# A change to a kernel

A Trainium2 kernel in raw Bass. Each change is traced through the code before it is run; then its result is given, and at the end why.

## The inputs

From the reference program:

~~~python
kernel_name = 'mk_gps_d2_gnn_r16_a26f34'
~~~

The reference program's inputs, by name, type and shape:

~~~text
x: float32 [3125, 256]
src: int32 [100000]
dst: int32 [100000]
edge_weight: float32 [100000]
L0_gnn_W_self: float32 [256, 256]
L0_gnn_W_neighbor: float32 [256, 256]
L0_gnn_bias: float32 [256]
L0_mix_W_qkv: float32 [256, 768]
L0_mix_b_qkv: float32 [768]
L0_mix_W_out: float32 [256, 256]
L0_mix_b_out: float32 [256]
L0_ffn_W1: float32 [256, 1024]
L0_ffn_b1: float32 [1024]
L0_ffn_Wg: float32 [1024, 8]
L0_ffn_bg: float32 [8]
L0_ffn_Wd: float32 [8, 1024, 256]
L0_ffn_bd: float32 [8, 256]
L1_gnn_weight: float32 [256, 256]
L1_gnn_bias: float32 [256]
L1_mix_Wq: float32 [256, 256]
L1_mix_bq: float32 [256]
L1_mix_Wk: float32 [256, 256]
L1_mix_bk: float32 [256]
L1_mix_Wv: float32 [256, 256]
L1_mix_bv: float32 [256]
L1_mix_Wo: float32 [256, 256]
L1_mix_bo: float32 [256]
L1_mix_W1: float32 [256, 1024]
L1_mix_b1: float32 [1024]
L1_mix_W2: float32 [1024, 256]
L1_mix_b2: float32 [256]
L1_mix_ln1_g: float32 [256]
L1_mix_ln1_b: float32 [256]
L1_mix_ln2_g: float32 [256]
L1_mix_ln2_b: float32 [256]
L1_ffn_Wg: float32 [256, 8]
L1_ffn_bg: float32 [8]
L1_ffn_W1: float32 [8, 256, 512]
L1_ffn_b1: float32 [8, 512]
L1_ffn_W2: float32 [8, 512, 256]
L1_ffn_b2: float32 [8, 256]
~~~

## The kernel

This version passes the check below. Parts that the changes do not touch are left out, as marked.

~~~python
import math
from contextlib import ExitStack
import concourse.bass as bass
from concourse import mybir
F32 = mybir.dt.float32
BF16 = mybir.dt.bfloat16
I32 = mybir.dt.int32
ALU = mybir.AluOpType
ACT = mybir.ActivationFunctionType
AX = mybir.AxisListType
N, E, D = 3125, 100000, 256
B = 125
NB = N // B
KC = D // 128
NT = E // B
TR, TC = 100, NT // 100
GS, GR = 8, 4
CH = GS * GR
NTP = NT + CH + 1
MAXT = NT - CH + 1
# ... lines 21 to 28 left out
NS = NB // G
HALVES = ((0, 3 * B), (3 * B, G * B))
PT = 2 * B
MAXP = -(-N // PT)
CAP = N + PT
# ... lines 34 to 41 stand in the diff
    eng.sem_clear(sem)
class Chain:
    def __init__(self, eng, sem):
        self.eng, self.sem, self.n = eng, sem, 0
# ... lines 46 to 49 left out
    def restart(self):
        if self.n:
            self.eng.sem_clear(self.sem)
        self.n = 0
def program(nc, a, out):
    ctx = ExitStack()
    with ctx:
        def sb(name, shape, dt=F32):
            return ctx.enter_context(nc.sbuf_tensor(name, shape, dt))
        def sem(name):
            return ctx.enter_context(nc.semaphore(name))
        def pair(name):
            return [sem(name + "0"), sem(name + "1")]
        banks = [ctx.enter_context(nc.psum_tensor(f"bank{i}", [128, 512], F32)) for i in range(8)]
        ps_agg, ps_kv = banks[0], banks[7]
# ... lines 65 to 70 left out
        agg_rows1 = nc.dram_tensor("agg_rows1", (N, D + 1), F32).ap()
# ... lines 72 to 80 left out
        base = sb("base", [B, NB])
        base_col = sb("base_col", [NB, 1])
        ones = sb("ones", [128, B])
# ... lines 84 to 90 left out
        dst_f = sb("dst_f", [B, NTP])
        w_f = sb("w_f", [B, NTP])
        src_i = sb("src_i", [B, NTP], I32)
        lo_tab = sb("lo_tab", [1, NB], I32)
        tail_n = sb("tail_n", [1, NB], I32)
        cum_tab = sb("cum_tab", [1, NB + 1], I32)
# ... lines 97 to 99 left out
        idx_tail = sb("idx_tail", [B, 1], I32)
        dst_cur = sb("dst_cur", [B, CH])
        w_cur = sb("w_cur", [B, CH])
        dst_tail = sb("dst_tail", [B, 1])
        w_tail = sb("w_tail", [B, 1])
        xg = sb("xg", [B, CH + 1, D + 1])
        oh = sb("oh", [B, CH + 1, B])
# ... lines 107 to 114 left out
        p_cur = sb("p_cur", [B, G])
# ... lines 116 to 148 left out
        def cut(at, n, parts=B):
# ... lines 150 to 166 left out
        y_big = xg[0:B, 0:NB, 0:D]
# ... lines 168 to 183 left out
        def scratch(rows, at, n):
            return xg[0:rows, at:at + n, :].rearrange("p a b -> p (a b)")
        e_i32 = [scratch(TR, 4 * i, 4)[:, 0:TC * B].bitcast(I32) for i in range(2)]
        e_f32 = [scratch(TR, 8 + 4 * i, 4)[:, 0:TC * B] for i in range(3)]
        dig_lo, dig_hi = (cut(2560 + i * (NT // 2), NT // 2).bitcast(BF16) for i in range(2))
        oh_lo = [cut(2560 + NT + i * (DT * B // 2), DT * B // 2).bitcast(BF16)
# ... lines 190 to 193 left out
        src_lo, src_hi = cut(2560 + NT, NT), cut(2560 + 2 * NT, NT)
        range_t = scratch(NB, 0, 16)
        t_min, t_max, t_msk, t_val, t_iot = (range_t[:, NT * i:NT * i + NT] for i in range(5))
# ... lines 197 to 209 left out
            sem(n) for n in ("gather_buffer_clear", "w_prep", "w_prep_ps", "w_prep2", "setup_done"))
        xg_full = [sem(f"rows_full{k}") for k in range(GR)]
        xg_free = [sem(f"rows_free{k}") for k in range(GR)]
# ... lines 213 to 220 stand in the diff
        h_act, h_dve, h_free = pair("hidden_ps_full"), pair("proj_ps_full"), pair("hidden_ps_free")
        y_dve, y_free = pair("y_ps_full"), pair("y_ps_free")
        ps_full = sem("ps_stage_full")
# ... lines 224 to 253 left out
        def rows(ap, s):
            return ap[ds(s * (G * B), G * B), :].rearrange("(i p) d -> p i d", p=B)
# ... lines 256 to 261 left out
        def pair_rows(ap, e, t):
            if isinstance(t, int):
                return ap[t * PT + e * CAP:t * PT + e * CAP + PT, :].rearrange("(i p) d -> p i d", p=B)
            return ap[ds(t * PT + e * CAP, PT), :].rearrange("(i p) d -> p i d", p=B)
        def loads(layer, e):
            return 16 * (2, 3)[layer] * (e // 2 + 1) + 16 * 2 * (E0 // 2) * layer
# ... lines 268 to 270 left out
        block = ctx.enter_context(nc.Block())
        @block.sync
        def _(sp):
# ... lines 274 to 276 left out
            def sorted_rows(layer):
                sp.wait_ge(routes_full, layer + 1)
# ... lines 279 to 282 left out
                sp.wait_ge(tails_stored, 16 * E0 * (layer + 1))
                sp.wait_ge((rowx_free, fout_free)[layer], 16)
                sp.wait_ge(scattered, 16 * (NB * (1, 3)[layer] + 1))
# ... lines 286 to 320 left out
            sp.dma_start(lo_tab[:, :], block_lo.rearrange("b o -> o b")).then_inc(blk_loaded, 16)
            sp.dma_start(tail_n[:, :], block_n.rearrange("b o -> o b")).then_inc(blk_loaded, 16)
# ... lines 323 to 331 left out
            with sp.Fori(0, NS) as s:
                take(sp, xa_used)
                sp.dma_start(x1, rows(a["x"], s)).then_inc(xa_in, 16)
                sp.dma_start(y, rows(feat0, s)).then_inc(xa_in, 16)
                take(sp, rowa_full)
                sp.dma_start(rows(rows_a, s), row_a).then_inc(rowa_free, 16)
# ... lines 338 to 343 left out
            with sp.Fori(0, NS) as s:
                take(sp, rowa_used)
                sp.dma_start(row_a, rows(rows_a, s)).then_inc(rowa_in, 16)
                take(sp, aggs_ready)
                sp.dma_start(agg_s[:, :, 0:D], rows(agg_rows0, s)).then_inc(rowa_in, 16)
                take(sp, rowx_full)
                sp.dma_start(rows(rows_x, s), x1).then_inc(rowx_free, 16)
            sorted_rows(0)
            for s in range(NS):
                sp.wait_ge(msg_full, s + 1)
                sp.dma_start(rows(feat1, s), msg[s % 2]).then_inc(msg_stored[s % 2], 16)
# ... lines 355 to 364 left out
            with sp.Fori(0, NS) as s:
                take(sp, q_full)
                sp.dma_start(rows(rows_b[:, 2 * D:3 * D], s), q1).then_inc(q_free, 16)
# ... lines 368 to 371 left out
            def nodes_in(s):
                take(sp, rowb_used)
                sp.dma_start(row_b, rows(rows_b, s)).then_inc(rowb_in, 16)
            def aggregates_in(s):
                take(sp, aggs_ready)
                take(sp, aggs_used)
                sp.dma_start(agg_s[:, :, :], rows(agg_rows1, s)).then_inc(aggs_in, 16)
            def result_out(s):
                take(sp, fout_full)
                sp.dma_start(rows(rows_x, s), f_out).then_inc(fout_free, 16)
# ... lines 382 to 389 left out
            def sum_step(s, j):
                if not (isinstance(s, int) and s < 2):
                    take(sp, sum_full[j])
                    sp.dma_start(rows(out, s - 2), sums[j][3]).then_inc(sum_free[j], 16)
                sp.dma_start(sums[j][0], rows(rows_x, s)).then_inc(sum_in[j], 16)
# ... lines 395 to 397 left out
            with sp.Fori(1, NS // 2) as p:
# ... lines 399 to 401 left out
            for j, s in ((1, NS - 2), (0, NS - 1)):
                take(sp, sum_full[j])
                sp.dma_start(rows(out, s), sums[j][3]).then_inc(sum_free[j], 16)
            for j in range(2):
                sp.wait_ge(sum_free[j], 16)
        @block.gpsimd
        def _(pool):
# ... lines 409 to 412 left out
            pool.memset(ones[:, :], 1.0)
            pool.memset(zeros[:, :], 0.0)
            pool.iota(next_col[:, :], [[1, 1]], base=1, channel_multiplier=1, allow_small_or_imprecise_dtypes=True)
            pool.iota(region[:, :], [[CAP, E0]], base=0, channel_multiplier=0, allow_small_or_imprecise_dtypes=True)
            pool.iota(pair_at[:, :], [[PT, MAXP]], base=0, channel_multiplier=0, allow_small_or_imprecise_dtypes=True)
            chain(pool.affine_select(out=ident[:, :], in_=ident[:, :], compare_op=ALU.not_equal, fill=1.0,
                                     base=0, pattern=[[-1, 128]], channel_multiplier=1))
            pool.iota(iota[:, :], [[1, B]], base=0, channel_multiplier=0, allow_small_or_imprecise_dtypes=True)
            pool.iota(base[:, :], [[B, NB]], base=0, channel_multiplier=0, allow_small_or_imprecise_dtypes=True)
            chain(pool.iota(base_col[:, :], [[1, 1]], base=0, channel_multiplier=B, allow_small_or_imprecise_dtypes=True))
            pool.memset(dst_f[:, NT:], -1.0)
            pool.memset(w_f[:, NT:], 0.0)
            chain(pool.memset(src_i[:, NT:], 0))
            chain.restart()
# ... lines 427 to 429 left out
            pool.iota(t_iot, [[1, NT]], base=0, channel_multiplier=0,
                      allow_small_or_imprecise_dtypes=True).then_inc(tile_iota, 1)
            take(pool, xg_clear)
            chain(pool.memset(xg[:, :, D:D + 1], 1.0))
            chain.restart()
            pool.wait_ge(feat0_stored, 80)
            pool.wait_ge(blk_loaded, 32)
            def indices(g):
                lo = pool.value_load(lo_tab[0:1, g % NB:g % NB + 1], min_val=0, max_val=NT - 1)
# ... lines 439 to 445 stand in the diff
                    take(pool, xg_free[k])
                    if k == GR - 1 and g + 1 < 2 * NB:
                        indices(g + 1)
                    for s in range(GS * k, GS * k + GS):
# ... lines 450 to 460 stand in the diff
                        bass.IndirectOffsetOnAxis(ap=idx_tail[:, 0:1], axis=0)).then_inc(tail_full, 16)
            def expert_w(layer, e):
                if layer or e >= 2:
                    take(pool, w_free[e % 2])
                full = w_full[e % 2]
                if layer == 0:
# ... lines 467 to 479 left out
            def collect(s, j, dsts):
                take(pool, got_used[j])
                n = len(dsts)
                chain(pool.tensor_copy(pos_get[j][:, 0:n, :], pos_tab[:, 0:n, ds(s * G, G)]))
                chain.restart()
# ... lines 485 to 510 left out
                pool.wait_ge(msg_stored[j], 16 * ((NS + 1 - j) // 2))
            for b in range(NB):
                gather(1, b, feat1)
                if b == NS:
                    for e in range(2):
                        expert_w(1, e)
                if b >= NS + AP + 1 and (b - NS - 1) % AP == 0:
                    scatter(2, row_a[:, :, D:2 * D])
            scatter(2, row_a[:, :, D:2 * D])
            for e in range(2, E1):
                expert_w(1, e)
            take(pool, sorted_done)
            with pool.Fori(0, NS // 2) as p:
# ... lines 524 to 526 left out
        @block.tensor
        def _(pe):
            def mm(o, w, r, first, last, check=True):
                return pe.matmul(o, w, r, start=first, stop=last, skip_group_check=not check)
            def zero(ps, cols, start, stop):
                return mm(ps[:, 0:cols], zero_w[:, :], zero_r[:, 0:cols], start, stop, False)
            def turn(ps, at, src, n=B):
                return pe.transpose(ps[:, at:at + n], src, ident[0:n, 0:n])
            def turn_rows(*srcs):
                for i in range(G):
                    take(pe, t_free[i % 2])
# ... lines 538 to 542 left out
                pe.wait_ge(t_full, i + 1)
                if i == G - 1:
                    pe.sem_clear(t_full)
# ... lines 546 to 552 stand in the diff
                if g >= 2:
                    pe.wait_ge(edge_ps_free, g - 1)
                ps = ps_h[g % 2]
# ... lines 556 to 567 left out
            for r in range(KC):
                for c in range(KC):
                    mm(ps_y[1][:, D * r:D * r + D], t4f[:, 128 * (KC * r + c):128 * (KC * r + c) + 128],
                       wo[:, c, :], c == 0, c == KC - 1)
            for c in range(KC):
# ... lines 573 to 599 stand in the diff
                    for t in range(DT):
                        last = mm(ps_kv[0:B, 0:NB], oh_lo[j][:, :, t], oh_hi[j][:, :, t], False, False, False)
                    last.then_inc(deg_free[j], 1)
            def hidden(w):
                for j in range(w.shape[2] // 128):
                    for half, (lo, hi) in enumerate(HALVES):
                        take(pe, h_free[half])
                        for c in range(KC):
                            last = mm(ps_h[half][:, 0:hi - lo], w[:, c, 128 * j:128 * j + 128], t4[:, c, lo:hi],
                                      c == 0, c == KC - 1)
                        last.then_inc(h_act[half], 1)
            def gates(lhs, n):
                take(pe, t_free[0])
                for i in range(G):
                    for j in range(n):
                        last = mm(ps_t[0][0:B, 8 * i:8 * i + 8], lhs(j, i), wg[:, j, :], j == 0, j == n - 1)
                last.then_inc(ps_full, 1)
            def ranks():
                take(pe, v_full)
                take(pe, t_free[0])
                for i in range(G):
                    o = ps_t[0][0:B, E0 * i:E0 * i + E0]
                    mm(o, upper[:, :], gate[:, i, :], True, i == 0)
                    for j in range(i):
                        mm(o, ones[0:B, :], gate[:, j, :], False, j == i - 1)
                for i in range(G):
                    last = mm(ps_t[0][0:B, E0 * G:E0 * G + E0], ones[0:B, :], gate[:, i, :], i == 0, i == G - 1)
                last.then_inc(ps_full, 1)
            def experts(layer, w1, w2, n):
                def turn_pair():
                    take(pe, xin_full, 16)
                    take(pe, t_free[0])
# ... lines 632 to 635 left out
                pe.wait_ge(routes_full, layer + 1)
                turn_pair()
                for e in range(E0):
                    trips = pe.value_load(pair_tab[0:1, e:e + 1], min_val=1, max_val=MAXP)
                    pe.wait_ge(w_full[e % 2], loads(layer, e))
                    with pe.Fori(0, trips):
                        take(pe, t_full)
                        for j in range(n):
                            take(pe, h_free[j % 2])
                            for c in range(KC):
                                last = mm(ps_h[j % 2][:, 0:PT], w1(e)[:, c, 128 * j:128 * j + 128], t4[:, c, 0:PT],
# ... lines 647 to 688 left out
            zero(ps_kv, 512, False, True).then_inc(sums_full, 1)
# ... lines 690 to 705 left out
            def layer0(s, more):
                def agg(i):
                    if i < more:
                        aggregate(s * AB + AA * NS + i, D, 0, 0)
                    if more:
                        degrees()
# ... lines 712 to 714 left out
                for i in range(G):
                    turned(i)
                    take(pe, y_free[i % 2])
                    for k, w in enumerate((wn, wn, kvo, kvo)):
                        last = mm(ps_y[i % 2][0:B, 0:D], at(k, i), w[:, k % 2, :], k == 0, k == 3)
                    last.then_inc(y_dve[i % 2], 1)
                agg(1)
# ... lines 722 to 725 left out
                hidden(w_h)
                agg(2)
                take(pe, ht_full[0])
                gates(lambda j, i: ht[:, j, B * i:B * i + B], J0)
                agg(3)
                ranks()
                if more:
                    degrees()
            def project1(s):
                pe.wait_ge(nodes_full, s + 1)
                turn_rows(n_big[:, G * s:G * s + G, :])
                for i in range(G):
                    turned(i)
                    take(pe, h_free[i % 2])
                    for c in range(KC):
                        last = mm(ps_h[i % 2][0:B, :], at(c, i), wqkv1[:, c, 0:512], c == 0, c == 1)
                    last.then_inc(h_dve[i % 2], 1)
                    take(pe, y_free[i % 2])
                    for c in range(KC):
                        last = mm(ps_y[i % 2][0:B, 0:D], at(c, i), wqkv1[:, c, 512:768], c == 0, c == 1)
                    last.then_inc(y_dve[i % 2], 1)
                aggregate(s, D + 1, 1, total)
                take(pe, phi_full)
                for i in range(G):
                    for c in range(KC):
                        last = mm(ps_kv[:, 129 * c:129 * c + 129], ek[:, i, D + 128 * c:D + 128 * c + 128], v1[:, i, c, :],
                                  False, False, False)
                last.then_inc(k4_used, 1)
            with pe.Fori(0, NS - 2) as s:
# ... lines 755 to 757 left out
            zero(ps_kv, NB, False, True).then_inc(deg_ps_full, 1)
            experts(0, lambda e: w_h, lambda e: wd_sb[e % 2], J0)
            zero(ps_kv, 258, True, False)
            total = pe.value_load(cum_tab[0:1, NB:NB + 1], min_val=NB, max_val=MAXT * NB)
            for s in range(NS):
# ... lines 763 to 773 stand in the diff
                    turned(i)
                    take(pe, h_free[i % 2])
# ... lines 776 to 782 stand in the diff
                    turned(i)
                    take(pe, y_free[i % 2])
# ... lines 785 to 807 stand in the diff
                    turned(i)
                    take(pe, y_free[i % 2])
# ... lines 810 to 826 stand in the diff
            chain = Chain(act, act_s)
            def copy_turned(n):
                for i in range(G):
# ... lines 830 to 832 left out
                    act.sem_inc(t_free[i % 2], 1)
                    act.sem_inc(t_full, 1)
                chain.restart()
# ... lines 836 to 841 left out
            def units(slot, n, b, func):
                for j in range(n):
                    for half, (lo, hi) in enumerate(HALVES):
                        take(act, h_act[half])
                        last = act.activation(ht[:, slot + j, lo:hi], ps_h[half][:, 0:hi - lo], func, bias=b(j))
                        if j < n - 1 or half == 0:
                            last.then_inc(h_free[half], 1)
                chain(last)
                act.sem_inc(h_free[1], 1)
                act.sem_inc(ht_full[slot // 4], 1)
                chain.restart()
            def keep_aggregate(b, ap):
                cols = ap.shape[1]
                take(act, agg_full)
                take(act, aggt_free, 16)
                chain(act.activation(agg_t[:, 0:cols], ps_agg[0:B, 0:cols], ACT.Copy))
                act.sem_inc(agg_free, 1)
                act.dma_start(ap[ds(b * B, B), :], agg_t[:, 0:cols]).then_inc(aggt_free, 16)
                chain.restart()
            def step_ready():
                take(act, aggt_free, 16)
                act.sem_inc(aggt_free, 16)
                act.sem_inc(aggs_ready, 1)
            def experts(layer, n, b):
                def copy_pair():
# ... lines 867 to 870 left out
                    act.sem_inc(t_free[0], 1)
                    act.sem_inc(t_full, 1)
                act.wait_ge(routes_full, layer + 1)
# ... lines 874 to 876 left out
                for e in range(E0):
                    trips = act.value_load(pair_tab[0:1, e:e + 1], min_val=1, max_val=MAXP)
                    first = act.value_load(before_tab[0:1, e:e + 1], min_val=e, max_val=ALLP - E0 + e)
                    with act.Fori(0, trips) as t:
                        for j in range(n):
                            take(act, h_act[j % 2])
                            last = act.activation(ht[:, j, 0:PT], ps_h[j % 2][:, 0:PT], ACT.Gelu, bias=b(e, j))
                            if j < n - 1:
                                last.then_inc(h_free[j % 2], 1)
                        chain(last)
                        act.sem_inc(ht_full[0], 1)
                        act.sem_inc(h_free[(n - 1) % 2], 1)
                        copy_pair()
                        take(act, yout_full)
                        pair = nc.s_assert_within(act.snap(first + t), 0, ALLP - 1,
                                                  skip_runtime_bounds_check_because="ALLP pairs hold all rows")
# ... lines 893 to 897 left out
            with act.Fori(0, NS) as s:
# ... lines 899 to 910 left out
                chain.restart()
                take(act, act_in)
                act.activation(ek[:, :, D:2 * D], ek[:, :, 0:D], ACT.Square).then_inc(k4_full, 1)
                for i in range(AA):
                    keep_aggregate(s * AA + i, agg_rows0)
            step_ready()
            root(st2[:, 0:2])
            act.wait_ge(l_b1, 16)
            def layer0(s, more):
                def agg(i):
                    if i < more:
                        keep_aggregate(s * AB + AA * NS + i, agg_rows0)
                agg(0)
                copy_turned(4)
                root(sd[:, :])
                agg(1)
                if more == AB:
                    step_ready()
                copy_turned(2)
                units(0, J0, lambda j: b1_col[:, j:j + 1], ACT.Gelu)
                agg(2)
                exp(lt[:, :, :])
                agg(3)
                if 0 < more < AB:
                    step_ready()
            def project1(s):
# ... lines 937 to 941 left out
                keep_aggregate(s, agg_rows1)
            with act.Fori(0, NS - 2) as s:
# ... lines 944 to 946 left out
            root(inv_out[:, :])
            experts(0, J0, lambda e, j: b1_col[:, j:j + 1])
            with act.Fori(0, NS):
                root(sd[:, :])
            with act.Fori(0, NS) as s:
# ... lines 952 to 987 stand in the diff
            chain = Chain(dve, dve_s)
            ts, tt, stt = dve.tensor_scalar, dve.tensor_tensor, dve.scalar_tensor_tensor
            def root():
# ... lines 991 to 1009 left out
            def norm(dst, src, g=None, beta=None):
                norm_sums(src)
                norm_rows(dst, src, g, beta)
            def norm_rows(dst, src, g=None, beta=None):
                chain(ts(sd[:, :], mv[:, :, 1], LN_EPS, None, ALU.add))
                root()
                chain(dve.reciprocal(rs[:, :], sd[:, :]))
                for i in range(G):
                    last = ts(dst[:, i, :], src[:, i, :], mv[:, i, 0:1], rs[:, i:i + 1], ALU.subtract, ALU.mult)
                chain(last)
                if g is not None:
# ... lines 1021 to 1023 left out
            ts(upper[:, :], iota[0:B, :], next_col[:, 0:1], None, ALU.is_ge)
# ... lines 1025 to 1064 left out
            chain(ts(t_msk, t_max, base_col[:, 0:1], None, ALU.is_ge))
            chain(ts(t_min, t_min, base_col[:, 0:1], float(B), ALU.subtract, ALU.is_lt))
# ... lines 1067 to 1069 left out
            chain(ts(t_msk, t_msk, -10000.0, 10000.0, ALU.mult, ALU.add))
            chain(tt(t_val, t_val, t_msk, ALU.add))
            chain(dve.tensor_reduce(blk[:, 0:1], t_val, AX.X, ALU.min))
            chain(ts(blk[:, 2:3], blk[:, 0:1], 9000.0, None, ALU.is_lt))
            chain(tt(blk[:, 0:1], blk[:, 0:1], blk[:, 2:3], ALU.mult))
            chain(tt(blk[:, 1:2], blk[:, 1:2], blk[:, 0:1], ALU.subtract))
            chain(ts(blk[:, 1:2], blk[:, 1:2], 1.0 - CH, 1.0, ALU.add, ALU.max))
            chain(dve.tensor_copy(blk_i[:, 0:2], blk[:, 0:2]))
            dve.sem_inc(blk_full, 1)
            chain.restart()
# ... lines 1080 to 1082 left out
            chain(dve.tensor_copy(n_f[:, :], tail_n[:, :]))
            chain(dve.tensor_tensor_scan(cum_f[:, 1:NB + 1], ones[0:1, 0:NB], n_f[:, :], 0.0, ALU.mult, ALU.add))
            chain(dve.tensor_copy(cum_tab[:, :], cum_f[:, :]))
# ... lines 1086 to 1090 left out
            chain(ts(st4, st4, 1.0 / D, None, ALU.mult))
            chain(tt(wq4, wq4, st4.unsqueeze(3).to_broadcast([128, KC, 2, D]), ALU.subtract))
            bq2 = bias0[:, 0:512].rearrange("p (h n) -> p h n", h=2)
            chain(dve.tensor_reduce(st[:, 0, 0:2], bq2, AX.X, ALU.add))
            chain(ts(st[:, 0, 0:2], st[:, 0, 0:2], 1.0 / D, None, ALU.mult))
            chain(tt(bq2, bq2, st[:, 0, 0:2].unsqueeze(2).to_broadcast([B, 2, D]), ALU.subtract))
            take(dve, w_prep_ps)
            for c in range(KC):
                ts(bv_rows[:, c, :], ones[:, :], b1_col[:, c:c + 1], None, ALU.mult)
# ... lines 1100 to 1105 left out
            chain(tt(bias0[:, 3 * D:], bias0[:, 3 * D:], b_tmp, ALU.add))
            chain.restart()
            chain(dve.memset(st2[:, :], 0.0))
# ... lines 1109 to 1121 stand in the diff
                            last = ts(oh[:, s, :], iota[:, :], dst_cur[:, s:s + 1], w_cur[:, s:s + 1],
                                      ALU.is_equal, ALU.mult)
                        else:
                            last = ts(oh[:, s, :], iota[:, :], dst_cur[:, s:s + 1], None, ALU.is_equal)
                    last.then_inc(oh_full[k], 1)
                chain.restart()
            def tails(b, weighted):
                lo = dve.value_load(lo_tab[0:1, ds(b, 1)], min_val=0, max_val=NT - 1)
                n = dve.value_load(tail_n[0:1, ds(b, 1)], min_val=1, max_val=MAXT)
                chain.restart()
# ... lines 1132 to 1138 stand in the diff
                    if weighted:
                        ts(oh[:, CH, :], iota[:, :], dst_tail[:, 0:1], w_tail[:, 0:1],
                           ALU.is_equal, ALU.mult).then_inc(tail_oh_full, 1)
                    else:
                        ts(oh[:, CH, :], iota[:, :], dst_tail[:, 0:1], None, ALU.is_equal).then_inc(tail_oh_full, 1)
                    chain.restart()
# ... lines 1145 to 1153 left out
            with dve.Fori(0, NS) as s:
                take(dve, xa_in, 32)
                dve.sem_inc(v_full, 1)
                onehots(s * AA, True)
                for i in range(G):
                    take(dve, h_dve[i % 2])
                    tt(row_b[:, i, 0:512], ps_h[i % 2][0:B, :], bias0[:, 0:512], ALU.add).then_inc(h_free[i % 2], 1)
# ... lines 1161 to 1165 left out
                    if i < G - 1:
                        last.then_inc(y_free[i % 2], 1)
                chain(last)
                dve.sem_inc(y_free[0], 1)
                dve.sem_inc(act_in, 1)
                chain(tt(row_a[:, :, 0:D], row_a[:, :, 0:D], x1, ALU.add))
                tails(s * AA, True)
                take(dve, act_out)
                chain(ts(st[:, 4:6, :], st[:, 0:2, :], 1e-7, None, ALU.add))
                chain(dve.reciprocal(st[:, 6:8, :], st[:, 4:6, :]))
                chain(tt(st[:, 8, :], st[:, 6, :], st[:, 3, :], ALU.mult))
                chain(ts(st[:, 9, :], st[:, 8, :], 1e-12, None, ALU.max))
                chain(dve.reciprocal(st[:, 10, :], st[:, 9, :]))
                chain(tt(st[:, 11, :], st[:, 10, :], st[:, 6, :], ALU.mult))
                for i in range(G):
                    last = ts(ek[:, i, 0:D], row_b[:, i, D:2 * D], st[:, 7, i:i + 1], None, ALU.mult)
# ... lines 1182 to 1190 left out
                dve.sem_inc(t_free[0], 1)
# ... lines 1192 to 1207 left out
            dve.sem_inc(y_free[0], 1)
# ... lines 1209 to 1211 left out
            dve.sem_inc(y_free[1], 1)
# ... lines 1213 to 1234 left out
            def positions(s, masks):
# ... lines 1236 to 1239 left out
                dve.sem_inc(t_free[0], 1)
# ... lines 1241 to 1271 left out
            def experts(layer):
                for e in range(E0):
                    trips = dve.value_load(pair_tab[0:1, e:e + 1], min_val=1, max_val=MAXP)
                    dve.wait_ge(w_full[e % 2], loads(layer, e))
                    chain.restart()
                    with dve.Fori(0, trips):
                        take(dve, yout_free, 16)
                        for i in range(2):
                            take(dve, y_dve[i])
                            last = tt(y_out[:, i, :], ps_y[i][0:B, 0:D], be[:, e % 2, :], ALU.add)
                            if i == 0:
                                last.then_inc(y_free[0], 1)
                        chain(last)
                        dve.sem_inc(y_free[1], 1)
# ... lines 1286 to 1291 left out
            def layer0(s, more):
                def hots(i):
                    if 0 < i < more or i == AB == more:
                        onehots(s * AB + AA * NS + i, True)
                    if 0 < i < more:
                        tails(s * AB + AA * NS + i, True)
# ... lines 1298 to 1313 left out
                dve.wait_ge(scattered, landed if isinstance(s, int) else dve.snap(landed))
# ... lines 1315 to 1323 left out
                dve.sem_inc(t_free[0], 1)
# ... lines 1325 to 1342 left out
            def nodes1(s):
                at = slice(G * s, G * s + G)
# ... lines 1345 to 1351 left out
                norm(n, h)
# ... lines 1353 to 1355 left out
                iv = inv_out[:, at].unsqueeze(2).to_broadcast([B, G, D])
                chain(tt(msg[s % 2], n, iv, ALU.mult))
                dve.sem_inc(msg_full, 1)
                chain.restart()
            def project1(s):
                take(dve, k4_used)
                dve.memset(v1[:, :, :, 128:129], 1.0)
                for i in range(G):
                    take(dve, h_dve[i % 2])
                    tt(row_a[:, i, :], ps_h[i % 2][0:B, :], bias1[:, 0:512], ALU.add).then_inc(h_free[i % 2], 1)
# ... lines 1366 to 1368 left out
                    if i < G - 1:
                        last.then_inc(y_free[i % 2], 1)
                chain(last)
                dve.sem_inc(y_free[0], 1)
                for n in (1, 0):
                    chain(ts(ek[:, :, D * n:D * n + D], row_a[:, :, D * n:D * n + D], 0.0, None, ALU.min))
# ... lines 1375 to 1384 left out
                chain.restart()
                tails(s, False)
                onehots(s + 1, False)
            onehots(AA * NS, True)
            with dve.Fori(0, NS - 2) as s:
                layer0(s, AB)
            layer0(NS - 2, AB - 1)
            layer0(NS - 1, 0)
            take(dve, deg_ps_full)
            chain(ts(inv_out[:, :], ps_kv[0:B, 0:NB], 1.0, None, ALU.max))
# ... lines 1395 to 1405 stand in the diff
            with dve.Fori(0, NS) as s:
                project1(s)
            take(dve, k4_used)
# ... lines 1409 to 1414 left out
            for h in range(4):
                p = slice(DH * h, DH * h + DH)
                kv = ps_kv[p, 0:258].rearrange("p (c n) -> p c n", c=KC)
                dve.tensor_copy(kvd[p, :, DH * h:DH * h + DH], kv[:, :, DH * h:DH * h + DH])
                last = dve.tensor_copy(kvd[p, :, 128 + h:129 + h], kv[:, :, 128:129])
            chain(last)
# ... lines 1421 to 1437 stand in the diff
                    chain(ts(lt[:, i, :].rearrange("p (c h) -> p c h", c=KC), num[:, :, 128:132], 1e-6, None, ALU.add))
                    chain(dve.reciprocal(lt[:, i, :], lt[:, i, :]))
                    for c in range(KC):
                        last = tt(y[:, i, 128 * c:128 * c + 128].rearrange("p (h n) -> p h n", h=4),
                                  num[:, c, 0:128].rearrange("p (h n) -> p h n", h=4),
                                  lt[:, i, 4 * c:4 * c + 4].unsqueeze(2).to_broadcast([B, 4, DH]), ALU.mult)
                    if i < G - 1:
                        last.then_inc(h_free[i % 2], 1)
# ... lines 1446 to 1469 stand in the diff
                chain(dve.reciprocal(rs[:, :], sd[:, :]))
                for i in range(G):
# ... lines 1472 to 1477 stand in the diff
                dve.wait_ge(scattered, landed if isinstance(s, int) else dve.snap(landed))
                chain(ts(row_a[:, :, D:2 * D], row_a[:, :, 0:D], 0.0, None, ALU.min))
                dve.sem_inc(act_in, 1)
                take(dve, act_out)
                chain(stt(out=row_a[:, :, 0:D], in0=row_a[:, :, 0:D], scalar=0.0, in1=row_a[:, :, D:2 * D],
                          op0=ALU.max, op1=ALU.add))
                take(dve, fout_free, 16)
                chain(stt(out=f_out, in0=row_a[:, :, 0:D], scalar=-1.0, in1=x1, op0=ALU.add, op1=ALU.add))
# ... lines 1486 to 1491 stand in the diff
                dve.sem_inc(t_free[0], 1)
                first_max(lg[:, :, :], lt[:, :, :])
                chain(stt(out=lg[:, :, :], in0=lt[:, :, :], scalar=-3.0e38, in1=lg[:, :, :], op0=ALU.mult, op1=ALU.add))
# ... lines 1495 to 1510 stand in the diff
            for j in range(2):
                dve.sem_inc(got_used[j], 1)
            def sum_step(p, j, first, last):
                resid, one, two, o = sums[j]
                take(dve, sum_in[j], 16)
                if not first:
                    take(dve, sum_free[j], 16)
                landed = (p + 1) * (32 * G)
                dve.wait_ge(got[j], landed if isinstance(p, int) else dve.snap(landed))
# ... lines 1520 to 1524 left out
                chain.restart()
            for j in range(2):
                sum_step(0, j, True, False)
            with dve.Fori(1, NS // 2) as p:
# ... lines 1529 to 1550 left out
~~~

## The check

Each version is built for the chip and then run in the instruction-level simulator with its race detector on. The run must end, and the outputs must be finite and agree with the reference within bounds. A version can fail by a data race, a semaphore race, a deadlock, NaN or inf, wrong values, a read of memory that it has not written, or a refusal by the build. The simulator fills memory that was never written with NaN and refuses most reads of bytes that still belong to an earlier tile.

## Change 1, to the kernel above

~~~diff
--- before.py
+++ after.py
@@ -34,8 +34,12 @@
 ALLP = 2 * N // PT + E0
 DT = 20
 AA, AB = 2, 4
-MIX, MIX_LAST = (1, 2, 3), (0, 1, 2, 3)
-AP = len(MIX) + 1
+AP = 4
+ALL = tuple(range(GR))
+LO, HI = ALL[:GR // 2], ALL[GR // 2:]
+MID = {"rows": ((0, LO),), "heads": ((0, HI),), "norm": ((1, LO),), "hidden": ((1, HI),),
+       "aggs": ((2, ALL),), "elu": ((3, LO),), "ranks": ((3, HI),)}
+LAST = {"rows": ((0, ALL),), "heads": ((1, ALL),), "norm": ((2, ALL),), "hidden": ((3, ALL),)}
 ds = bass.ds
 def take(eng, sem, n=1):
     eng.wait_ge(sem, n)
@@ -213,8 +217,7 @@
         oh_full = [sem(f"onehot_full{k}") for k in range(GR)]
         oh_free = [sem(f"onehot_free{k}") for k in range(GR)]
         idx_full, tail_idx = sem("indices_full"), sem("tail_index_full")
-        tail_full, tail_free = sem("tail_rows_full"), sem("tail_rows_free")
-        tail_oh_full, tail_oh_free = sem("tail_onehot_full"), sem("tail_onehot_free")
+        tail_full, tail_free, tail_oh_full = sem("tail_rows_full"), sem("tail_free"), sem("tail_onehot_full")
         pool_s = sem("pool_steps")
         agg_full, agg_free = sem("agg_ps_full"), sem("agg_ps_free")
         t_act, t_free = pair("turned_ps_full"), pair("turned_ps_free")
@@ -439,7 +442,6 @@
                 pool.tensor_copy(idx_cur[g % 2][:, :], src_i[:, ds(lo, CH)]).then_inc(idx_full, 1)
             def gather(layer, b, feat):
                 g = layer * NB + b
-                lo = pool.value_load(lo_tab[0:1, b:b + 1], min_val=0, max_val=NT - 1)
                 n = pool.value_load(tail_n[0:1, b:b + 1], min_val=1, max_val=MAXT)
                 take(pool, idx_full)
                 for k in range(GR):
@@ -450,11 +452,7 @@
                         pool.indirect_dma_start(
                             xg[:, s, 0:D], None, feat,
                             bass.IndirectOffsetOnAxis(ap=idx_cur[g % 2][:, s:s + 1], axis=0)).then_inc(xg_full[k], 16)
-                with pool.Fori(0, n) as c:
-                    at = nc.s_assert_within(pool.snap(lo + c + CH), 0, NTP - 1,
-                                            skip_runtime_bounds_check_because="a block's last tile lies inside the table")
-                    take(pool, tail_free)
-                    pool.tensor_copy(idx_tail[:, :], src_i[:, ds(at, 1)]).then_inc(tail_idx, 1)
+                with pool.Fori(0, n):
                     take(pool, tail_idx)
                     pool.indirect_dma_start(
                         xg[:, CH, 0:D], None, feat,
@@ -546,7 +544,7 @@
             def at(k, i):
                 return t4[:, k, B * i:B * i + B]
             pe.wait_ge(const_full, 1)
-            for s in xg_free + oh_free + [tail_free, tail_oh_free, agg_free] + t_free + h_free + y_free:
+            for s in xg_free + oh_free + [tail_free, agg_free] + t_free + h_free + y_free:
                 pe.sem_inc(s, 1)
             take(pe, edge_f_full)
             for g in range(6):
@@ -573,27 +571,29 @@
                 last = mm(ps_t[0][0:B, 0:D], bv_rows[:, c, :], wo[:, c, :], c == 0, c == KC - 1)
             last.then_inc(w_prep_ps, 1)
             take(pe, setup_done)
-            def aggregate(b, cols, layer, before):
-                first = pe.value_load(cum_tab[0:1, ds(b, 1)], min_val=0, max_val=MAXT * NB)
-                n = pe.value_load(tail_n[0:1, ds(b, 1)], min_val=1, max_val=MAXT)
+            def aggregate(b, cols, layer, before, groups=ALL):
                 landed = (b + layer * NB + 1) * (16 * GS)
                 landed = landed if isinstance(landed, int) else pe.snap(landed)
-                take(pe, agg_free)
-                for k in range(GR):
+                if groups[0] == 0:
+                    take(pe, agg_free)
+                for k in groups:
                     take(pe, oh_full[k])
                     pe.wait_ge(xg_full[k], landed)
                     for s in range(GS * k, GS * k + GS):
                         last = mm(ps_agg[0:B, 0:cols], oh[:, s, :], xg[:, s, 0:cols], s == 0, False, False)
-                        if k and s == GS * k:
+                        if k > groups[0] and s == GS * k:
                             last.then_inc(oh_free[k - 1], 1)
                     last.then_inc(xg_free[k], 1)
-                with pe.Fori(0, n) as c:
-                    take(pe, tail_oh_full)
-                    pe.wait_ge(tail_full, pe.snap((before + first + c + 1) * 16))
-                    mm(ps_agg[0:B, 0:cols], oh[:, CH, :], xg[:, CH, 0:cols], False, False, False).then_inc(tail_free, 1)
-                    zero(ps_agg, cols, False, False).then_inc(tail_oh_free, 1)
-                zero(ps_agg, cols, False, False).then_inc(oh_free[GR - 1], 1)
-                zero(ps_agg, cols, False, True).then_inc(agg_full, 1)
+                if groups[-1] == GR - 1:
+                    first = pe.value_load(cum_tab[0:1, ds(b, 1)], min_val=0, max_val=MAXT * NB)
+                    n = pe.value_load(tail_n[0:1, ds(b, 1)], min_val=1, max_val=MAXT)
+                    with pe.Fori(0, n) as c:
+                        take(pe, tail_oh_full)
+                        pe.wait_ge(tail_full, pe.snap((before + first + c + 1) * 16))
+                        mm(ps_agg[0:B, 0:cols], oh[:, CH, :], xg[:, CH, 0:cols], False, False, False).then_inc(tail_free, 1)
+                zero(ps_agg, cols, False, False).then_inc(oh_free[groups[-1]], 1)
+                if groups[-1] == GR - 1:
+                    zero(ps_agg, cols, False, True).then_inc(agg_full, 1)
             def degrees():
                 for j in range(2):
                     take(pe, deg_full[j])
@@ -763,11 +763,11 @@
                 project1(s)
             zero(ps_kv, 258, False, True).then_inc(sums_full, 1)
             pe.wait_ge(l_c, 16 * 7)
-            def mixer(b, stages):
-                def agg(i):
-                    if i in stages:
-                        aggregate(b + stages.index(i), D + 1, 1, total)
-                agg(0)
+            def beside(stage, b, plan):
+                for j, groups in plan.get(stage, ()):
+                    aggregate(b + j, D + 1, 1, total, groups)
+            def mixer(b, plan):
+                beside("rows", b, plan)
                 take(pe, v_full)
                 turn_rows(row_b[:, :, 2 * D:3 * D])
                 for i in range(G):
@@ -776,7 +776,7 @@
                     for c in range(KC):
                         last = mm(ps_h[i % 2][0:B, 132 * c:132 * c + 132], at(c, i), kvd[:, c, :], True, True)
                     last.then_inc(h_dve[i % 2], 1)
-                agg(1)
+                beside("heads", b, plan)
                 take(pe, v_full)
                 turn_rows(y)
                 for i in range(G):
@@ -785,23 +785,21 @@
                     for c in range(KC):
                         last = mm(ps_y[i % 2][0:B, 0:D], at(c, i), wo[:, c, :], c == 0, c == 1)
                     last.then_inc(y_dve[i % 2], 1)
-                agg(2)
+                beside("norm", b, plan)
                 take(pe, v_full)
                 turn_rows(x1)
                 for i in range(G):
                     turned(i)
                 hidden(w_h)
-                agg(3)
+                beside("hidden", b, plan)
                 take(pe, ht_full[0])
                 for i in range(G):
                     take(pe, y_free[i % 2])
                     for j in range(JF):
                         last = mm(ps_y[i % 2][0:B, 0:D], ht[:, j, B * i:B * i + B], w2m[:, j, :], j == 0, j == JF - 1)
                     last.then_inc(y_dve[i % 2], 1)
-                agg(4)
-            def graph(b, n):
-                if n:
-                    aggregate(b, D + 1, 1, total)
+            def graph(b, plan):
+                beside("aggs", b, plan)
                 take(pe, v_full)
                 turn_rows(agg_s)
                 for i in range(G):
@@ -810,17 +808,19 @@
                     for c in range(KC):
                         last = mm(ps_y[i % 2][0:B, 0:D], at(c, i), wn[:, c, :], c == 0, c == 1)
                     last.then_inc(y_dve[i % 2], 1)
+                beside("elu", b, plan)
                 take(pe, v_full)
                 turn_rows(row_a[:, :, D:2 * D])
                 for i in range(G):
                     turned(i)
                 gates(lambda j, i: at(j, i), KC)
+                beside("ranks", b, plan)
                 ranks()
             with pe.Fori(0, NS - 1) as p:
-                mixer(p * AP + NS, MIX)
-                graph(p * AP + (NS + len(MIX)), 1)
-            mixer(NB - len(MIX_LAST), MIX_LAST)
-            graph(NB, 0)
+                mixer(p * AP + NS, MID)
+                graph(p * AP + NS, MID)
+            mixer(NB - AP, LAST)
+            graph(NB - AP, LAST)
             experts(1, lambda e: w1e_sb[e % 2], lambda e: w2e_sb[e % 2], J1)
         @block.scalar
         def _(act):
@@ -952,36 +952,36 @@
                 project1(s)
             act.wait_ge(l_c, 16 * 7)
             act.wait_ge(l_l1, 16 * 7)
-            def mixer(b, stages):
-                def agg(i):
-                    if i in stages:
-                        keep_aggregate(b + stages.index(i), agg_rows1)
-                agg(0)
+            def beside(stage, b, plan):
+                for j, groups in plan.get(stage, ()):
+                    if groups[-1] == GR - 1:
+                        keep_aggregate(b + j, agg_rows1)
+            def mixer(b, plan):
+                beside("rows", b, plan)
                 copy_turned(2)
-                agg(1)
+                beside("heads", b, plan)
                 copy_turned(2)
                 root(sd[:, :])
-                agg(2)
+                beside("norm", b, plan)
                 copy_turned(2)
                 units(0, JF, lambda j: b1_col[:, j:j + 1], ACT.Relu)
-                agg(3)
+                beside("hidden", b, plan)
+                step_ready()
                 root(sd[:, :])
-                agg(4)
-            def graph(b, n):
+            def graph(b, plan):
                 root(sd[:, :])
-                if n:
-                    keep_aggregate(b, agg_rows1)
+                beside("aggs", b, plan)
                 copy_turned(2)
                 exp(row_a[:, :, D:2 * D])
                 root(sd[:, :])
+                beside("elu", b, plan)
                 copy_turned(2)
+                beside("ranks", b, plan)
             with act.Fori(0, NS - 1) as p:
-                mixer(p * AP + NS, MIX)
-                step_ready()
-                graph(p * AP + (NS + len(MIX)), 1)
-            mixer(NB - len(MIX_LAST), MIX_LAST)
-            step_ready()
-            graph(NB, 0)
+                mixer(p * AP + NS, MID)
+                graph(p * AP + NS, MID)
+            mixer(NB - AP, LAST)
+            graph(NB - AP, LAST)
             experts(1, J1, lambda e, j: b1e_col[:, e, j:j + 1])
         @block.vector
         def _(dve):
@@ -1109,13 +1109,14 @@
             dve.sem_inc(setup_done, 1)
             dve.sem_inc(xa_used, 1)
             chain.restart()
-            def onehots(b, weighted):
-                lo = dve.value_load(lo_tab[0:1, ds(b, 1)], min_val=0, max_val=NT - 1)
+            def onehots(b, weighted, groups=ALL):
                 chain.restart()
-                if weighted:
-                    dve.tensor_copy(w_cur[:, :], w_f[:, ds(lo, CH)])
-                chain(ts(dst_cur[:, :], dst_f[:, ds(lo, CH)], base[:, ds(b, 1)], None, ALU.subtract))
-                for k in range(GR):
+                if groups[0] == 0:
+                    lo = dve.value_load(lo_tab[0:1, ds(b, 1)], min_val=0, max_val=NT - 1)
+                    if weighted:
+                        dve.tensor_copy(w_cur[:, :], w_f[:, ds(lo, CH)])
+                    chain(ts(dst_cur[:, :], dst_f[:, ds(lo, CH)], base[:, ds(b, 1)], None, ALU.subtract))
+                for k in groups:
                     take(dve, oh_free[k])
                     for s in range(GS * k, GS * k + GS):
                         if weighted:
@@ -1132,7 +1133,8 @@
                 with dve.Fori(0, n) as c:
                     at = nc.s_assert_within(dve.snap(lo + c + CH), 0, NTP - 1,
                                             skip_runtime_bounds_check_because="a block's last tile lies inside the table")
-                    take(dve, tail_oh_free)
+                    take(dve, tail_free)
+                    dve.tensor_copy(idx_tail[:, :], src_i[:, ds(at, 1)]).then_inc(tail_idx, 1)
                     if weighted:
                         dve.tensor_copy(w_tail[:, :], w_f[:, ds(at, 1)])
                     chain(ts(dst_tail[:, :], dst_f[:, ds(at, 1)], base[:, ds(b, 1)], None, ALU.subtract))
@@ -1395,11 +1397,11 @@
             root()
             chain(dve.reciprocal(inv_out[:, :], inv_out[:, :]))
             routes(1)
+            onehots(0, False)
             experts(0)
             dve.sem_inc(k4_used, 1)
             for s in range(NS):
                 nodes1(s)
-            onehots(0, False)
             dve.wait_ge(nodes_stored, 32)
             for j in range(2):
                 dve.wait_ge(msg_stored[j], 16 * ((NS + 1 - j) // 2))
@@ -1421,17 +1423,16 @@
             chain.restart()
             dve.wait_ge(l_c, 16 * 7)
             dve.wait_ge(l_bc, 16 * 7)
-            def mixer(b, stages, more):
-                def hots(i):
-                    if i in stages[1:]:
-                        onehots(b + stages.index(i), False)
-                    if i in stages:
-                        tails(b + stages.index(i), False)
-                    if more and i == stages[-1] + 1:
-                        onehots(b + len(stages), False)
-                hots(0)
+            def beside(stage, b, plan):
+                for j, groups in plan.get(stage, ()):
+                    if groups[-1] == GR - 1:
+                        tails(b + j, False)
+                    if plan is MID or j < AP - 1:
+                        onehots(b + j + 1, False, groups)
+            def mixer(b, plan):
                 take(dve, rowb_in, 16)
                 dve.sem_inc(v_full, 1)
+                beside("rows", b, plan)
                 for i in range(G):
                     take(dve, h_dve[i % 2])
                     num = ps_h[i % 2][0:B, 0:264].rearrange("p (c n) -> p c n", c=KC)
@@ -1446,24 +1447,22 @@
                 chain(last)
                 dve.sem_inc(h_free[0], 1)
                 dve.sem_inc(v_full, 1)
-                hots(1)
+                beside("heads", b, plan)
                 each(lambda i: tt(x1[:, i, :], ps_y[i % 2][0:B, 0:D], row_b[:, i, D:2 * D], ALU.add), y_dve, y_free)
                 chain(tt(x1, x1, across(bc[:, 1, :]), ALU.add))
-                hots(2)
                 norm(x1, x1, bc[:, 3, :], bc[:, 4, :])
                 dve.sem_inc(v_full, 1)
-                hots(3)
+                beside("norm", b, plan)
+                beside("hidden", b, plan)
                 each(lambda i: tt(y[:, i, :], ps_y[i % 2][0:B, 0:D], x1[:, i, :], ALU.add), y_dve, y_free)
                 chain(tt(y, y, across(bc[:, 2, :]), ALU.add))
-                hots(4)
                 norm(y, y, bc[:, 5, :], bc[:, 6, :])
                 chain(tt(x1, y, row_b[:, :, 0:D], ALU.add))
                 dve.sem_inc(rowb_used, 1)
-                hots(5)
                 chain.restart()
-            def graph(s, b, n):
-                if n:
-                    tails(b, False)
+            def graph(s, b, plan):
+                for j, groups in plan.get("aggs", ()):
+                    tails(b + j, False)
                 take(dve, aggs_in, 16)
                 chain(ts(sd[:, :], agg_s[:, :, D], 1.0, None, ALU.max))
                 root()
@@ -1472,6 +1471,8 @@
                     last = ts(agg_s[:, i, 0:D], agg_s[:, i, 0:D], rs[:, i:i + 1], None, ALU.mult)
                 chain(last)
                 dve.sem_inc(v_full, 1)
+                for j, groups in plan.get("aggs", ()):
+                    onehots(b + j + 1, False, groups)
                 each(lambda i: tt(row_a[:, i, 0:D], ps_y[i % 2][0:B, 0:D], bc[:, 0, :], ALU.add), y_dve, y_free)
                 dve.sem_inc(aggs_used, 1)
                 landed = s * (32 * G) + 16 * (NB + 1)
@@ -1486,6 +1487,7 @@
                 dve.sem_inc(fout_full, 1)
                 norm(row_a[:, :, D:2 * D], f_out)
                 dve.sem_inc(v_full, 1)
+                beside("elu", b, plan)
                 take(dve, ps_full)
                 pg = ps_t[0][0:B, 0:8 * G].rearrange("p (i e) -> p i e", i=G)
                 chain(tt(lg[:, :, :], pg, bg_bc[:, :].unsqueeze(1).to_broadcast([B, G, 8]), ALU.add))
@@ -1495,16 +1497,15 @@
                 first_max(lg[:, :, :], lu[:, :, :])
                 chain(tt(gate[:, :, :], lt[:, :, :], lu[:, :, :], ALU.add))
                 dve.sem_inc(v_full, 1)
+                beside("ranks", b, plan)
                 positions(s, (lt[:, :, :], lu[:, :, :]))
-                if n:
-                    onehots(b + n, False)
                 chain.restart()
             dve.sem_inc(aggs_used, 1)
             with dve.Fori(0, NS - 1) as p:
-                mixer(p * AP + NS, MIX, True)
-                graph(p, p * AP + (NS + len(MIX)), 1)
-            mixer(NB - len(MIX_LAST), MIX_LAST, False)
-            graph(NS - 1, NB, 0)
+                mixer(p * AP + NS, MID)
+                graph(p, p * AP + NS, MID)
+            mixer(NB - AP, LAST)
+            graph(NS - 1, NB - AP, LAST)
             routes(2)
             experts(1)
             dve.sem_inc(rowx_used, 1)
~~~

### Trace

1. Hunks in order.
   - Constants: `MIX`/`MIX_LAST` become `MID`/`LAST`, tables of (block offset, groups); `AP = 4` as before.
   - Semaphores: `tail_oh_free` goes; `tail_free` stays.
   - gpsimd `gather`: no longer copies `idx_tail`; it only takes `tail_idx`.
   - PE: initial increments; `aggregate` gains `groups`; `mixer` and `graph` call `beside`.
   - ACT: `beside` keeps an aggregate only for plans ending in group 3; `step_ready()` moves into `mixer` after `beside("hidden")`.
   - DVE: `onehots` gains `groups`; `tails` writes `idx_tail`; `onehots(0, False)` moves before `experts(0)`; `mixer` and `graph` use the plan.

2. Sizes. `N, B = 3125, 125` gives NB = 25. G is not printed. Layer 0 covers `AA * NS` blocks, then AB per step for NS-2 steps, then AB-1: 2*5 + 4*3 + 3 = 25. So NS = 5 and G = 5. Also GR = 4, LO = (0, 1), HI = (2, 3).

3. Is the tail handshake still safe with one free semaphore? DVE takes `tail_free` (initially 1), writes `idx_tail`, increments `tail_idx`, writes `dst_tail` and `oh[:, CH, :]`, then increments `tail_oh_full`. The pool takes `tail_idx` and issues the gather. PE takes `tail_oh_full`, waits for `tail_full` at 16 per trip, and its matmul increments `tail_free`. That matmul reads both `oh[:, CH]` and `xg[:, CH]`, and runs after the gather has landed, so the next DVE write of any of the three is ordered. The second increment of `tail_idx` cannot occur before the pool has consumed the first. The wait `take(dve, tail_free)` closes it.

4. Who writes `src_i` before DVE reads it? The pool memsets `src_i[:, NT:]` in the same chained set-up as `dst_f[:, NT:]`, which DVE already reads. The main fill stands in lines left out. An int32 copy on DVE in SBUF is legal.

5. Does split `aggregate` keep its PSUM group? With LO, s runs 0..15 and `start` is true at s = 0 only; `agg_free` is taken there. Group 1's first matmul frees `oh_free[0]`, and the trailing `zero(..., False, False)` frees `oh_free[1]`. With HI, s runs 16..31 with no start; `oh_free[2]`, then the tails, then `oh_free[3]` and `agg_full`. Matmuls placed between use `ps_t` and `ps_h`, while `ps_agg` is `banks[0]`. The Trainium skill's PSUM page says a first-flag matmul clears bits only in its own bank, so bank 0's sum survives provided those names are other banks; their allocation is left out.

6. Does `dst_cur` survive between halves? DVE in step p with b = 4p + 5: rows writes `dst_cur` for b+1 and hots groups 0, 1; heads does tails(b) and groups 2, 3 of b+1; norm and hidden do the same for b+2 and tails(b+1). No other block writes `dst_cur` between LO and HI of one block. Sound.

7. Could pool order deadlock on the moved index copy? The pool scatters after gathers b = 10, 14, 18, 22. DVE's `wait_ge(scattered, landed)` in graph(1) needs the scatter after gather 10; tails(10) ran at "hidden" of p = 1 (b = 9, offset 1). For graph(2) it is 14, tails done at "hidden" with b = 13; for graph(3), 18, b = 17; for graph(4), 22 from `LAST` with b = 21. Each precedes the wait. Layer 0's scatter placement is left out.

8. PE against DVE in the first trip, b = 5. PE "rows" needs onehots(5), made in `project1(4)`. PE "heads" needs tails(5), which DVE reaches after draining `h_dve`, issued by PE before. PE "hidden" needs tails(6), which DVE reaches with only `oh_free[0..1]` pending from PE's "norm" work, already done. No cycle appears.

9. What must be stored before each `step_ready()`? SP's `aggregates_in(s)` takes `aggs_ready` and loads `rows(agg_rows1, s)`, blocks 5s to 5s+4. ACT now signals inside `mixer` after "hidden", when only offsets 0 and 1 of the step have been kept. The stored blocks therefore end at 4p + 6:
   - p = 0: needs up to 4, has up to 6.
   - p = 1: needs up to 9, has up to 10.
   - p = 2: needs up to 14, has up to 14.
   - p = 3: needs up to 19, has up to 18.
   - Last: needs up to 24; `LAST` keeps 21..24 by "hidden".

   At p = 3 block 19 is missing. It is offset 2, `"aggs": ((2, ALL),)`, kept in `graph` by `beside("aggs", b, plan)`, after the signal. The previous mixer kept three blocks (17, 18, 19) before `step_ready()`.

10. Does anything else hold the load back? It also needs `aggs_used`, which DVE incremented in graph(2). `take(act, aggt_free, 16)` in `step_ready` proves only that block 18's store landed. Signals and takes balance in layer 0 (1 + 3 + 1 against 5), so no token is spare or missing. SP may issue the load of blocks 15..19 at once.

11. Is block 19's store ordered after that load? It waits for `agg_full`, hence DVE's `tails(b + j)`, which DVE runs before `take(dve, aggs_in, 16)`. So the load's completion orders nothing about the store. SP's read of rows 2375..2499 of `agg_rows1` and the ACT queue's write of the same rows are unordered in either direction. The skill's DMA page states that DMAs are ordered only by waiting on a completion semaphore, and none joins these two.

12. The consequence in values: these rows have no earlier writer, so the load would fetch unwritten DRAM bytes into `agg_s`, then used by `ts(sd[:, :], agg_s[:, :, D], 1.0, None, ALU.max)`. NaN is a second symptom of the same missing order.

13. Remaining place: `onehots(0, False)` before `experts(0)` takes `oh_free` left at 1 by layer 0's final aggregate. Whether `experts` overlays `oh` is in lines left out.

14. Weighing: the certain fault is step 9. At p = 3 the load of block 19's aggregate is released before its store, on every schedule, with no semaphore between the two DRAM accesses. The forecast is a data race on `agg_rows1`; unwritten data or NaN is the rival symptom.

Verdict before the run: it fails with a data race (chance of passing: 4 in 100).

### Result

The version produced NaN or inf.

~~~text
NonfiniteError: agg_rows1 has 32125 nan elements, 20%
~~~

## Trying a fix

Step 9 found this fault. The message's 32125 elements are 125 rows of 257, one block; its 20% is one of the five blocks in a load. The signal must follow the `"aggs"` store, and both must precede ACT's `root` in `graph`, which depends on the load.

~~~diff
--- before.py
+++ after.py
@@ -967,9 +967,9 @@
                 units(0, JF, lambda j: b1_col[:, j:j + 1], ACT.Relu)
                 beside("hidden", b, plan)
+                root(sd[:, :])
+            def graph(b, plan):
+                beside("aggs", b, plan)
                 step_ready()
                 root(sd[:, :])
-            def graph(b, plan):
-                root(sd[:, :])
-                beside("aggs", b, plan)
                 copy_turned(2)
                 exp(row_a[:, :, D:2 * D])
~~~

At p = 3 `step_ready` now waits for block 19's store, and `LAST` still keeps block 24 before it. PE's aggregate and DVE's `tails` for `"aggs"` both come before `aggs_in`, so the later signal closes no cycle at printed places. Each step still signals once. The risk is the left-out SP order and anything hidden in the last mixer or `experts(1)`; neither looks likely to fail. Chance of passing: 86 in 100.

The patched version passed the check.

The run confirms that one signal per step, sent after the "aggs" keep, passes the check; the patched version was not run on a chip. It cures the fault and keeps the split groups. It gives up the early load: every trip of the loop now waits for offset 2, though the counts for p = 0, 1 and 2 did not need it. Taking offset 2 at "hidden" in `MID` would be another, untested place.

## Why change 1 failed

The rule is in the code: a ready signal must follow the store of every block that its load reads. Before the change, the three blocks that `MIX` kept ahead of `step_ready()` met it. A chip would be harmed too: the Trainium skill's DMA page orders dependent DMAs only through a completion-semaphore wait, and no wait put the load after that store, so the load would fetch whatever those rows held before.

The trace in hindsight. Steps 9 and 10 reached the cause, and their counts hold on recount. Step 11 is false where it says that "the load's completion orders nothing about the store", where it calls the two accesses "unordered in either direction", and where it finds no completion semaphore that joins them: `aggs_in` does, with the load first. It followed the store only through `tails(b + j)` and missed ACT's `root(sd[:, :])` at the head of `graph`. The mixer's two norms use the two earlier `root` calls, so this one answers DVE's `root()` after `take(dve, aggs_in, 16)`. The bodies of `root` are left out; their call order on the two engines matches one for one. Step 14 repeated the error in "with no semaphore between the two DRAM accesses" and chose the wrong class. It forecast "a data race on `agg_rows1`" and, like step 12, put NaN second.

Step 11 asked about the order but did not read ACT's own program order. In the version that failed, the keep of block 19 stood behind that `root`, and so behind the load itself. The load therefore came first, and step 12 had already said that those rows have no earlier writer. With the stated NaN fill, the printed code pointed to NaN and to no race on these rows. The patched version had to move the keep ahead of that `root` along with the signal: a signal placed after a keep that itself waits for the load would have deadlocked.

To carry over. When a ready signal is moved earlier among pipelined stores, or a store that it covers is moved later, recount for every trip the last block stored against the last block the load needs. If the missing block holds float data in DRAM, has no earlier writer and its store waits, through other engines, on the load, expect the NaN fill and no race report for that pair.
